# A change to a kernel

A Trainium2 kernel in raw Bass. Each change is traced through the code before it is run; then its result is given, and at the end why.

## The inputs

From the reference program:

~~~python
kernel_name = 'mk_gnn_resnorm_d2_gnn_r8_237d4e'
~~~

The reference program's inputs, by name, type and shape:

~~~text
x: float32 [6250, 128]
src: int32 [100000]
dst: int32 [100000]
edge_attr_3: float32 [100000, 3]
edge_weight: float32 [100000]
L0_gnn_W_lin: float32 [128, 128]
L0_gnn_Wf1: float32 [50, 128]
L0_gnn_bf1: float32 [128]
L0_gnn_Wf2: float32 [128, 128]
L0_gnn_bf2: float32 [128]
L0_gnn_Wm1: float32 [128, 128]
L0_gnn_bm1: float32 [128]
L0_gnn_Wm2: float32 [128, 128]
L0_gnn_bm2: float32 [128]
L1_gnn_W_up0: float32 [32, 32]
L1_gnn_W_up1: float32 [32, 32]
L1_gnn_mlp_w0: float32 [8, 64]
L1_gnn_mlp_b0: float32 [64]
L1_gnn_mlp_w1: float32 [64, 64]
L1_gnn_mlp_b1: float32 [64]
L1_gnn_mlp_w2: float32 [64, 128]
L1_gnn_mlp_b2: float32 [128]
L1_gnn_W_out0: float32 [64, 32]
L1_gnn_W_out1: float32 [64, 32]
~~~

## The kernel

This version passes the check below. Parts that the changes do not touch are left out, as marked.

~~~python
from contextlib import ExitStack
import itertools
import math
import numpy as np
import concourse.bass as bass
from concourse import mybir
F32 = mybir.dt.float32
BF16 = mybir.dt.bfloat16
I32 = mybir.dt.int32
I16 = mybir.dt.int16
ALU = mybir.AluOpType
ACT = mybir.ActivationFunctionType
AXES = mybir.AxisListType
P = 128
HALF_CHUNKS = 4
HALF = HALF_CHUNKS * P
SLOTS = 4
PAIR = 2 * HALF
WINDOW = 128
UNIT_TILES = 4
WIDE = 4
LOADS_AHEAD = 7
OUT_SLOTS = 6
# ... lines 24 to 27 left out
MUL = 32
HIDDEN = 64
AVG_DEGREE = 16.0
SPREAD = 64
# ... lines 32 to 47 left out
    def __init__(self, rel, count, counter=None):
        self.rel, self.count, self.counter = rel, count, counter or Counter()
        self.slot, self.pair_slot, self.parity = rel % SLOTS, rel // 2 % 2, rel % 2
# ... lines 51 to 56 left out
    def upto(self, back=0):
        return self.counter.value(SLOTS, self.rel + 1 - back)
# ... lines 59 to 64 left out
def wait(eng, sem, value):
    if not isinstance(value, int) or value > 0:
        eng.wait_ge(sem, value)
# ... lines 68 to 85 left out
class Unit:
    def __init__(self, rel, tiles, rows, counter=None):
        self.rel, self.tiles, self.rows, self.counter = rel, tiles, rows, counter or Counter()
        self.slot, self.wide_slot = rel % 2, rel % WIDE
        self.cols = tiles * P if rows == P else rows
    def upto(self, back=0):
        return self.counter.value(WIDE, self.rel + 1 - back)
    def uses(self, scale):
        return self.counter.value(scale, (self.rel // WIDE + 1) * scale)
    def tile(self, scale=1, plus=0):
        return self.counter.value(WIDE * UNIT_TILES * scale, self.rel * UNIT_TILES * scale + plus)
def fixed_unit(number, nodes):
    if number < 0 or number * UNIT_TILES * P >= nodes:
        return None
    left = nodes - number * UNIT_TILES * P
    tiles = min(UNIT_TILES, -(-left // P))
    assert tiles == 1 or left >= tiles * P
    return Unit(number, tiles, min(P, left))
def for_units(eng, nodes, step, behind):
    whole = nodes // (UNIT_TILES * P) // WIDE
    units = -(-nodes // (UNIT_TILES * P))
# ... lines 107 to 109 left out
    if whole > peeled:
        with eng.Fori(peeled, whole) as it:
            counter = Counter(eng, it)
            for s in range(WIDE):
                step(lambda k: Unit(s - k, UNIT_TILES, P, counter))
    for n in range(WIDE * whole, units + behind):
        step(lambda k: fixed_unit(n - k, nodes))
def each_unit(eng, nodes, step):
    def own(back):
        if back(0) is not None:
            step(back(0))
    for_units(eng, nodes, own, 0)
class Rows:
    def __init__(self, layer, engine, chunk, start, apart, rows, halves):
        self.layer, self.engine, self.chunk = layer, engine, chunk
        self.start, self.apart, self.rows = start, apart, rows
        self.first = start + apart + 2
        self.count = (halves - 2 - self.first) // apart + 1
        assert apart % 2 == 0 and apart // 2 * rows >= P
    def number(self, n):
        k, rest = divmod(n - self.first, self.apart)
        return k if rest == 0 and 0 <= k < self.count else None
    def iterations(self):
        return [(self.first + k * self.apart) // SLOTS for k in range(self.count)]
    def place(self, k):
        n = self.first + k * self.apart
        return n // 2, n % 2 * HALF + self.chunk * P
    def of_pair(self, n):
        k, rest = divmod(n - self.start, self.apart)
        if not 0 <= k < self.count:
            return None, range(0)
        return k, range(min(rest // 2 * self.rows, P), min((rest // 2 + 1) * self.rows, P))
def complete_after(edges, nodes, halves):
    whole = nodes // (UNIT_TILES * P)
    ends = [edges / HALF * math.sqrt((u + 1) * UNIT_TILES * P / nodes) for u in range(whole)]
    return [min(2 * math.ceil((e + 1.5) / 2), halves) for e in ends] + [halves]
def build(nc, x, src, dst, edge_attr, edge_weight, W_lin, Wf1, bf1, Wf2, bf2, Wm1, bm1, Wm2, bm2,
          W_up0, W_up1, mlp_w0, mlp_b0, mlp_w1, mlp_b1, mlp_w2, mlp_b2, W_out0, W_out1, out, ctx):
    nodes, chans = x.shape
    edges = src.shape[0]
    iterations = edges // (SLOTS * HALF)
    halves = iterations * SLOTS
    chunks = halves * HALF_CHUNKS
    pairs = halves // 2
    pair_chunks = PAIR // P
    tiles = -(-nodes // P)
    last_unit = -(-nodes // (UNIT_TILES * P)) - 1
    units = [fixed_unit(u, nodes) for u in range(last_unit + 1)]
    complete = complete_after(edges, nodes, halves)
# ... lines 159 to 170 stand in the diff
        return ctx.enter_context(nc.sbuf_tensor(name, shape, dt))
    def sem(name):
        return ctx.enter_context(nc.semaphore(name))
    def sems(name, n):
        return [sem(f"{name}{i}") for i in range(n)]
    h_dram = nc.dram_tensor("h_table", (nodes, P), F32).ap()
    v_dram = nc.dram_tensor("up_table", (nodes, P), F32).ap()
    near_dram = nc.dram_tensor("near_lengths", (halves, HALF), F32).ap()
    emb_dram = nc.dram_tensor("radial_embedding", (pairs, 2 * BESSEL, HALF), F32).ap()
    x_sb = sb("x_sb", [P, tiles, P])
    sums = sb("sums", [P, 2, width])
    scratch = sums[:, 1, :]
    windows_iota = sb("windows_iota", [P, all_windows * WINDOW], I16)
    iota = sb("iota", [P, WINDOW])
    ident = sb("ident", [P, P])
    ones = sb("ones", [P, 1])
# ... lines 187 to 194 left out
    Wf2_sb, Wm1_sb, Wm2_sb = (sb(n, [P, P]) for n in ("Wf2_sb", "Wm1_sb", "Wm2_sb"))
# ... lines 196 to 214 left out
    bases = sb("bases", [1, halves], I32)
# ... lines 216 to 222 left out
    sent = sb("sent", [P, SLOTS, HALF_CHUNKS, P])
# ... lines 224 to 229 left out
    msg = sb("msg", [P, 2, HALF_CHUNKS, 2 * P + MUL])
    dots = sb("dots", [P, 2, HALF_CHUNKS, 3, MUL])
    dot = sb("dot", [P, 2, HALF_CHUNKS, MUL])
    onehot = sb("onehot", [P, 2, HALF_CHUNKS, WINDOW])
# ... lines 234 to 242 left out
    unit_in = sb("unit_in", [P, WIDE, UNIT_TILES, P])
    unit_T = sb("unit_T", [P, 2, UNIT_TILES * P])
    unit_soft = [unit_in[:, q].rearrange("p t c -> p (t c)") for q in range(2)]
    unit_hid = [unit_in[:, 2 + q].rearrange("p t c -> p (t c)") for q in range(2)]
    rows_out = [h[:, q, :].rearrange("p (t c) -> p t c", c=P) for h in (h1, h2) for q in range(2)] \
        + [unit_in[:, q] for q in (2, 3)]
    stats = sb("stats", [P, 2, UNIT_TILES, 6])
    mean_var = sb("mean_var", [P, len(units), UNIT_TILES, 2])
    inverse = sb("inverse", [P, len(units), UNIT_TILES])
    inverse_all = sb("inverse_all", [P, len(units), UNIT_TILES])
    lowest, pair_no, term = (sb(n, [P, 1]) for n in ("lowest", "pair_no", "term"))
    bank = [ctx.enter_context(nc.psum_tensor(f"bank{i}", [P, HALF], F32)) for i in range(8)]
    quads = [b[:, :].rearrange("p (j c) -> p j c", j=4) for b in bank]
    filtA = [bank[i] for i in (0, 1, 6, 7)]
    filtB = quads[2:4]
    filt1 = [quads[i] for i in (1, 2, 3, 6)]
    winps = bank[4:6]
    ways = [b[:, 2 * WINDOW:2 * WINDOW + 3 * HALF_CHUNKS].rearrange("p (j c) -> p j c", c=3)
            for b in winps]
    numbers = [b[:, HALF - WINDOW:] for b in winps]
    s_const = sem("s_const")
    s_ident = sem("s_ident")
    s_cleared = sem("s_cleared")
    s_pool = sem("s_pool")
    d_rows = sems("d_rows", 4)
    s_near, d_near = sem("s_near"), sem("d_near")
    d_wlin, d_weights, d_bias = sem("d_wlin"), sem("d_weights"), sem("d_bias")
    d_x, d_bases, d_up = sems("d_x", -(-len(units) // 2)), sem("d_bases"), sem("d_up")
    d_bparts = sem("d_bparts")
    s_blocks = sem("s_blocks")
    s_dve = sem("s_dve")
    s_own = sem("s_own")
    s_wT, s_wTc = sem("s_wT"), sem("s_wTc")
    s_turn, s_turned = sem("s_turn"), sem("s_turned")
    s_weights = sem("s_weights")
    s_flag, s_fits = sem("s_flag"), sem("s_fits")
    d_emb = sems("d_emb", 2)
    s_norm = sem("s_norm")
    s_ways_turned, s_ways_copied = sem("s_ways_turned"), sem("s_ways_copied")
    s_numbers = sem("s_numbers")
    s_table, s_out = sem("s_table"), sem("s_out")
    def unit_sems(phase):
        by_dma = {"stored": sems(f"{phase}_stored", OUT_SLOTS)}
        return by_dma | {k: sem(f"{phase}_{k}") for k in
                         ("turned", "copied", "product", "ready")}
    def dense_sems(phase):
        return {k: sem(f"{phase}_{k}") for k in
                ("first", "capped", "soft_e", "soft_l", "hidden", "second", "stats", "moments",
                 "log", "inverse", "saved", "normed", "turned", "copied", "product")}
    def norm_sems(phase):
        return {k: sem(f"{phase}_{k}") for k in
                ("second", "stats", "moments", "log", "inverse", "saved")}
# ... lines 295 to 301 stand in the diff
               ("act1", "filt2", "act2", "dots", "scaled", "dot", "ways"))[layer]
        return by_dma | {k: sem(f"L{layer}_{k}") for k in
                         ("filt1", "filt", "msg", "window", "added") + own}
    L0, L1 = edge_sems(0), edge_sems(1)
    d_by_rows = {r: sems(f"d_by_rows_{r.engine}{r.layer}_", 2) for r in row_halves}
    s_placed = {r: sem(f"s_placed_{r.engine}{r.layer}") for r in row_halves}
    every = [{k: sems(f"every{n}_{k}", 2) for k in ("onehot", "window", "added")} for n in range(2)]
    def stores_of(slot):
        return 16 * (last_unit // OUT_SLOTS + (slot <= last_unit % OUT_SLOTS))
    def ways_at(h):
        return h.rel - 8 if h.counter.eng is None and 8 <= h.rel < 8 + 14 else None
    def output_bank(u):
        return quads[0 if u is units[-1] else 7]
    def rows_of_layer(layer):
        return [r for r in row_halves if r.layer == layer]
    def chunks_by_rows(layer, n):
        return [r.chunk for r in rows_of_layer(layer) if r.number(n) is not None]
    def fetch_rows(eng, engine_type, r, table, some, k):
# ... lines 320 to 324 left out
        for first in range(some[0], some[-1] + 1, 7):
            now = range(first, min(first + 7, some[-1] + 1))
# ... lines 327 to 332 left out
    def early_at(n):
        return next((u for u in early if complete[u.rel] == n), None)
    def row_tile(u, t):
        return x_sb[0:u.rows, u.rel * UNIT_TILES + t, :]
    def unit_cols(u):
        return slice(u.rel * UNIT_TILES * P, u.rel * UNIT_TILES * P + u.cols)
    def table_rows(u):
        first = u.rel * UNIT_TILES * P
        return sums[0:u.rows, 1, first:first + u.tiles * P].rearrange("p (t c) -> p t c", c=P)
# ... lines 342 to 345 left out
    def by_chunk(tile_T, h):
        columns = tile_T[:, :, :].rearrange("p a b -> p (a b)")
        return columns[:, at(h.number(HALF_CHUNKS), HALF_CHUNKS)]
    @block.gpsimd
    def _(pool):
        g = nc.gpsimd
        g.memset(ident[:], 0.0).then_inc(s_pool, 1)
        pool.wait_ge(s_pool, 1)
        g.affine_select(out=ident[:], in_=ident[:], compare_op=ALU.not_equal, fill=1.0, base=0,
# ... lines 355 to 375 left out
        for w_sb, w in ((Wf2_sb, Wf2), (Wm1_sb, Wm1), (Wm2_sb, Wm2)):
# ... lines 377 to 386 left out
        for first in range(0, width, HALF):
            g.memset(sums[:, 0, first:min(first + HALF, width)], 0.0).then_inc(s_cleared, 1)
# ... lines 389 to 392 left out
        def gather(sm, table, layer):
            for n in range(halves):
# ... lines 395 to 411 left out
    def _(sp):
# ... lines 413 to 420 left out
        def store_table(sm, table, u):
            wait(sp, sm["ready"], u.upto())
            rows = table[unit_cols(u), :]
            slot = u.rel % OUT_SLOTS
            sp.dma_start(rows.rearrange("(t p) c -> p t c", p=u.rows),
                         rows_out[slot][0:u.rows, 0:u.tiles, :]).then_inc(sm["stored"][slot], 16)
# ... lines 427 to 462 left out
        def load_basis(h):
# ... lines 464 to 466 left out
            wait(sp, L0["filt1"], read)
            for s in range(2):
                first = s * SPREAD
                sp.dma_start(basis[first:first + RADIAL, g, :],
                             wt_halves[at(h.number(1, s), 1), :].broadcast_to([RADIAL, HALF]))\
                    .then_inc(L0["r_in"][g], 16)
                sp.dma_start(basis[first + RADIAL:first + ROWS, g, :],
                             near_dram[at(h.number(1, s), 1), :].broadcast_to([BESSEL, HALF]))\
                    .then_inc(L0["r_in"][g], 16)
        def move_basis(h):
# ... lines 477 to 482 left out
            if b.real():
                g = b.pair_slot
                wait(sp, L0["basis"], b.pair_upto())
# ... lines 486 to 511 left out
        def load_embedding(h):
# ... lines 513 to 515 left out
            wait(sp, L1["filt1"], h.pair_upto(2))
            sp.dma_start(emb_in[:, g, :],
                         emb_dram[at(h.pair(), 1), :, :].rearrange("a k e -> (a k) e"))\
                .then_inc(L1["r_in"][g], 16)
        def store_units(some, ready, table, rows_of_unit, sem):
            for u in some:
                sp.wait_ge(ready, u.rel + 1)
                rows = table[unit_cols(u), :]
                sp.dma_start(rows.rearrange("(t p) c -> p t c", p=u.rows), rows_of_unit(u))\
                    .then_inc(sem, 16)
# ... lines 526 to 539 left out
    def _(act):
# ... lines 541 to 545 left out
        a.activation(W_linT[:], bank[6][:, 0:P], ACT.Copy).then_inc(s_wTc, 1)
        def copy_turned(sm, u):
            wait(act, sm["turned"], u.upto())
            wait(act, sm["product"], u.upto(2))
            a.activation(unit_T[:, u.slot, 0:u.cols], bank[u.slot][:, 0:u.cols], ACT.Copy)\
                .then_inc(sm["copied"], 1)
        def copy_product(sm, u):
            wait(act, sm["product"], u.upto())
            slot = u.rel % OUT_SLOTS
            wait(act, sm["stored"][slot], u.rel // OUT_SLOTS * 16)
# ... lines 556 to 576 left out
        def root(sm, u):
# ... lines 578 to 582 left out
            a.activation(inverse[rows, u.rel, q], inverse[rows, u.rel, q], ACT.Exp, scale=-0.5)\
                .then_inc(sm["inverse"], 1)
        def all_roots(sm):
# ... lines 586 to 589 left out
            a.activation(inverse_all[:, :, :], inverse_all[:, :, :], ACT.Exp, scale=-0.5)\
                .then_inc(sm["inverse"], 1)
        def make_basis(h):
# ... lines 593 to 595 left out
            wait(act, L0["r_in"][g], h.uses(64))
            a.activation(rows, rows, ACT.Square, bias=neg_centers[used, :])\
                .then_inc(L0["squared"], 1)
            wait(act, L0["squared"], h.pair_upto())
            a.activation(rows, rows, ACT.Exp, scale=exp_scale[used, :], bias=exp_bias[used, :])\
                .then_inc(L0["basis"], 1)
# ... lines 602 to 662 left out
        for u in served[1]:
# ... lines 664 to 666 left out
        for u in served[2]:
# ... lines 668 to 670 left out
        def layer1(h):
            place_rows(1, L1, h.rel - 2)
            if h.parity == 0 and h.real():
                g = h.pair_slot
                wait(act, L1["filt1"], h.pair_upto())
                wait(act, L1["filt2"], h.pair_upto(2))
                a.activation(h1[:, g, :], bank[0][:], ACT.Silu, bias=b0_c).then_inc(L1["act1"], 1)
            if h.parity == 1:
                b = h.before(1)
                if b.real():
                    g = b.pair_slot
                    wait(act, L1["filt2"], b.pair_upto())
                    wait(act, L1["filt"], b.upto(3))
                    a.activation(h2[:, g, :], bank[0][:], ACT.Silu, bias=b1_c)\
                        .then_inc(L1["act2"], 1)
            u = early_at(h.rel - 8)
            if u is not None:
# ... lines 688 to 696 left out
        all_roots(dense1_any)
    @block.tensor
    def _(pe):
        t_ = nc.tensor
        pe.wait_ge(s_ident, 1)
        pe.wait_ge(d_wlin, 16)
        t_.transpose(bank[6][:, 0:P], W_lin_sb[:], ident[:]).then_inc(s_wT, 1)
        turns = [0]
        def turn_rows(rows):
            if turns[0] >= 2:
                pe.wait_ge(s_turned, turns[0] - 1)
            for j, r in enumerate(rows):
                last = t_.transpose(quads[6 + turns[0] % 2][:, j, 0:pairs], r,
                                    ident[0:pairs, 0:pairs])
            last.then_inc(s_turn, 1)
# ... lines 712 to 716 left out
        def turn_unit(sm, u):
            pe.wait_ge(d_x[u.rel // 2], 16 * min(2, len(units) - u.rel // 2 * 2))
            wait(pe, sm["copied"], u.upto(2))
            for t in range(u.tiles):
                last = t_.transpose(bank[u.slot][:, t * P:t * P + u.rows], row_tile(u, t),
                                    ident[0:u.rows, 0:u.rows])
            last.then_inc(sm["turned"], 1)
        def product_unit(sm, u, weight):
            wait(pe, sm["copied"], u.upto())
            wait(pe, sm["ready"], u.upto(2))
            for t in range(u.tiles):
                last = t_.matmul(quads[2 + u.slot][0:u.rows, t, :],
                                 unit_T[:, u.slot, t * P:t * P + u.rows], weight[:],
                                 start=True, stop=True)
            last.then_inc(sm["product"], 1)
# ... lines 732 to 737 left out
                turn_all(src_f)
        product_unit(table0, units[-1], W_linT)
        pe.wait_ge(s_dve, 3)
        turn_all(rel2)
        pe.wait_ge(s_fits, 1)
        pe.wait_ge(s_const, 1)
        pe.wait_ge(s_turned, 4)
        t_.matmul(bank[6][0:1, 0:1], fits_row[:], ones[0:pairs, :], start=True, stop=True)\
            .then_inc(s_flag, 1)
        def turn_ways(part):
            c, first = part // 2, part % 2 * 4
            if part == 0:
                pe.wait_ge(d_rows[3], 16)
            wait(pe, s_ways_copied, part)
            for j in range(first, first + 4):
                last = t_.transpose(quads[3][:, j - first, 0:pairs],
# ... lines 754 to 766 stand in the diff
            b = h.before(2)
            wait(pe, sm["added"], b.upto())
            ps = winps[p][:, :].rearrange("p (k n) -> p k n", n=WINDOW)
            for k in range(outputs):
                for j in range(HALF_CHUNKS):
                    last = t_.matmul(ps[:, k, :], msg[:, p, j, k * P:(k + 1) * P],
                                     onehot[:, p, j, :], start=(j == 0),
                                     stop=(j == HALF_CHUNKS - 1))
            last.then_inc(sm["window"], 1)
        def every_window(sm, ev, h, outputs):
            p = h.parity
            first = h.number(all_windows // 2)
            with pe.Fori(1, all_windows // 2 + 1) as i:
                use = pe.snap(i + first)
                wait(pe, sm["msg"], h.upto())
                for q in range(2):
                    ps = winps[q][:, :].rearrange("p (k n) -> p k n", n=WINDOW)
                    pe.wait_ge(ev["onehot"][q], use)
                    pe.wait_ge(ev["added"][q], use)
                    for k in range(outputs):
                        for j in range(HALF_CHUNKS):
                            last = t_.matmul(ps[:, k, :], msg[:, p, j, k * P:(k + 1) * P],
                                             onehot[:, q, j, :], start=(j == 0),
                                             stop=(j == HALF_CHUNKS - 1))
                    last.then_inc(ev["window"][q], 1)
        def after(h, k):
            return Half(h.rel + k, h.count, h.counter)
        def hidden0(h):
            o = after(h, 1)
            wait(pe, L0["basis"], h.pair_upto())
            b = o.before(SLOTS)
            wait(pe, L0["soft"], b.upto())
            for part in range(2):
                cs = slice(part * HALF // 2, (part + 1) * HALF // 2)
                for q in (h, o):
                    rows = slice(q.parity * SPREAD, q.parity * SPREAD + RADIAL)
                    last = t_.matmul(filtA[q.slot][:, cs], Wf1_sb[rows, :],
                                     basis[rows, q.pair_slot, cs], start=True, stop=True,
                                     skip_group_check=True)
                    if part == 1:
                        last.then_inc(L0["filt1"], 1)
        def filter0(h):
            p = h.parity
            b = h.before(1)
# ... lines 811 to 817 stand in the diff
            b = h.before(2)
            wait(pe, L1["act2"], b.pair_upto())
            t_.matmul(bank[0][:, :], w0_sb[:], emb_in[:, g, :], start=True, stop=True)\
                .then_inc(L1["filt1"], 1)
        def second1(h):
            g = h.pair_slot
            wait(pe, L1["act1"], h.pair_upto())
            t_.matmul(bank[0][:, :], w1_sb[:], h1[:, g, :], start=True, stop=True)\
                .then_inc(L1["filt2"], 1)
        def filter1(h):
            o = after(h, 1)
            g = h.pair_slot
            b = o.before(SLOTS)
            wait(pe, L1["msg"], b.upto())
            wait(pe, L1["act2"], h.pair_upto())
            for j in range(HALF_CHUNKS):
                for q in (h, o):
                    rows = slice(q.parity * HIDDEN, (q.parity + 1) * HIDDEN)
                    t_.matmul(filt1[q.slot][:, j, :], h2[rows, g, j * P:(j + 1) * P],
                              w2_sb[rows, :], start=(j == 0), stop=False, skip_group_check=True)
            for q in (h, o):
                three = slice(q.parity * HIDDEN, q.parity * HIDDEN + 3)
                t_.matmul(filt1[q.slot], ones_bf[three, :],
                          bias3[three, 2:3, :].broadcast_to([3, HALF_CHUNKS, P]),
                          start=False, stop=True, skip_group_check=True).then_inc(L1["filt"], 1)
        def first_unit(sm, u, out_bank):
# ... lines 844 to 864 stand in the diff
            for t in range(u.tiles):
                last = t_.matmul(out_quads[0:u.rows, t, :],
                                 unit_T[:, u.slot, t * P:t * P + u.rows], W_up_sb[:],
                                 start=True, stop=True)
            last.then_inc(sm["product"], 1)
        def layer0(h):
            if ways_at(h) is not None and ways_at(h) < 6:
                turn_ways(ways_at(h))
            if h.parity == 0 and h.real():
                hidden0(h)
            b = h.before(5)
            if b.real():
                window_sums(L0, b, 1)
            b = h.before(3)
            if b.real():
                filter0(b)
            u = early_at(h.rel - 7)
            if u is not None:
                wait(pe, s_rows, u.upto(1))
# ... lines 884 to 889 stand in the diff
                turn_new(dense0, u, bank[3])
            u = early_at(h.rel - 12)
            if u is not None and u is not early[-1]:
# ... lines 893 to 911 stand in the diff
                turn_new(dense0_any, u, bank[0])
# ... lines 913 to 926 stand in the diff
                wait(pe, dense1_any["saved"], u.upto())
        def layer1(h):
            if h.parity == 0 and h.real():
                hidden1(h)
            b = h.before(1)
            if h.parity == 1 and b.real():
                second1(b)
            b = h.before(3)
            if b.parity == 0 and b.real():
                filter1(b)
            b = h.before(5)
            if b.real():
                window_sums(L1, b, 2)
            u = early_at(h.rel - 6)
            if u is not None:
                wait(pe, s_done, u.upto(1))
                output_unit(dense1, u, output_bank(u))
        def layer0_any(h):
# ... lines 945 to 950 left out
            every_window(L0, every[0], h, 1)
        def layer1_any(h):
# ... lines 953 to 956 left out
            every_window(L1, every[1], h, 2)
# ... lines 958 to 973 left out
        with pe.If(flag):
            all_halves(iterations, layer1, 5)
            wait(pe, s_done, len(early))
# ... lines 977 to 982 left out
    def _(dve):
# ... lines 984 to 989 left out
        turned = [0]
        def copy_turn(tile_T):
            for j in (0, 4):
                turned[0] += 1
                dve.wait_ge(s_turn, turned[0])
                v.tensor_copy(tile_T[:, :, j:j + 4].rearrange("p g j -> p j g"),
                              quads[6 + (turned[0] - 1) % 2][:, :, 0:pairs]).then_inc(s_turned, 1)
        for w_sb in (w0_sb, w1_sb, W_up_sb, W_outA, W_outB):
            last = v.memset(w_sb[:], 0.0)
        last.then_inc(s_blocks, 1)
# ... lines 1000 to 1005 left out
        v.tensor_tensor(rel_f, d3, d3[:, :, 0:1].broadcast_to([pairs, 2, HALF]),
                        ALU.subtract).then_inc(s_dve, 1)
        dve.wait_ge(d_rows[2], 16)
        then(v.tensor_scalar(beyond, wt_rows, 1.0, FAR, ALU.is_gt, ALU.mult))
# ... lines 1010 to 1070 left out
        def add_window(sm, h, outputs, base):
# ... lines 1072 to 1074 left out
            wait(dve, sm["added"], b.upto())
            here = sums[:, 0:outputs, at(base, WINDOW)]
            v.tensor_tensor(here, here, ps[:, 0:outputs, :], ALU.add).then_inc(sm["added"], 1)
        def cap0(h):
            p = h.parity
            b = h.before(2)
            wait(dve, L0["soft"], b.upto())
            wait(dve, L0["filt1"], h.upto())
            v.tensor_scalar(soft[:, p, :], filtA[h.slot][:, :], bf1_c, EXP_CAP, ALU.add, ALU.min)\
                .then_inc(L0["capped"], 1)
        def soft0(h):
            p = h.parity
            b = h.before(2)
            wait(dve, L0["filt"], b.upto())
            wait(dve, L0["logged"], h.upto())
            v.scalar_tensor_tensor(out=hid[:, p, :], in0=filtA[h.slot][:, :], scalar=bf1_s,
                                   in1=soft[:, p, :], op0=ALU.add, op1=ALU.max)\
                .then_inc(L0["soft"], 1)
        def rows_there(layer, sm, h):
            last = h.counter.start * SLOTS + h.rel
            fewer = sum(len(chunks_by_rows(layer, n)) for n in range(h.slot, last + 1, SLOTS))
            wait(dve, sm["landed"][h.slot],
# ... lines 1097 to 1100 left out
        def msg0(h):
            p = h.parity
            wait(dve, L0["filt"], h.upto())
            rows_there(0, L0, h)
            b = h.before(2)
            wait(dve, L0["window"], b.upto())
            v.tensor_tensor(msg[:, p, :, 0:P], filtB[0], sent[:, h.slot], ALU.mult)\
                .then_inc(L0["msg"], 1)
        def msg1(h):
            p = h.parity
            filt = filt1[h.slot].rearrange("p j (i m) -> p j i m", m=MUL)
# ... lines 1112 to 1115 left out
            v.tensor_copy(ways[p], dirT[:, :, :, :].rearrange("p a b c -> p (a b) c")
                          [:, at(h.number(HALF_CHUNKS), HALF_CHUNKS), :])\
                .then_inc(L1["ways"], 1)
            wait(dve, L1["ways"], h.upto())
            rows_there(1, L1, h)
            v.tensor_tensor(dots[:, p], vec, dirs, ALU.mult).then_inc(L1["dots"], 1)
            wait(dve, L1["filt"], h.upto())
            b = h.before(2)
            wait(dve, L1["window"], b.upto())
            scaled = msg[:, p, :, :].rearrange("p j (q m) -> p j q m", m=MUL)[:, :, 0:9:8, :]
            v.tensor_tensor(scaled, filt[:, :, 0:2, :],
                            rows[:, :, 0:MUL].rearrange("p j (a m) -> p j a m", a=1)
                            .broadcast_to([P, HALF_CHUNKS, 2, MUL]), ALU.mult)\
                .then_inc(L1["scaled"], 1)
            wait(dve, L1["dots"], h.upto())
            v.tensor_reduce(dot[:, p], dots[:, p].rearrange("p j c m -> p j m c"), AXES.X, ALU.add)\
                .then_inc(L1["dot"], 1)
            v.tensor_tensor(msg[:, p, :, MUL:P].rearrange("p j (c m) -> p j c m", m=MUL), vec,
                            filt[:, :, 2:3, :].broadcast_to(cube), ALU.mult)
            wait(dve, L1["scaled"], h.upto())
            v.tensor_tensor(msg[:, p, :, P + MUL:2 * P].rearrange("p j (c m) -> p j c m", m=MUL),
                            msg[:, p, :, 2 * P:].rearrange("p j (a m) -> p j a m", a=1)
                            .broadcast_to(cube), dirs, ALU.mult)
            wait(dve, L1["dot"], h.upto())
            v.tensor_tensor(msg[:, p, :, P:P + MUL], filt[:, :, 3, :], dot[:, p], ALU.mult)\
                .then_inc(L1["msg"], 1)
        def loop_layer(step, lag):
            def load_bases(first, n):
                if n <= 0:
                    return []
                _, values = nc.values_load_multi_w_load_instructions(
                    bases[0:1, at(first, n)], engines=[mybir.EngineType.DVE], min_val=0,
# ... lines 1148 to 1150 left out
            for first in range(-lag, count, SLOTS):
                values = load_bases(max(first, 0), min(first + SLOTS, count) - max(first, 0))
                for i in range(first, min(first + SLOTS, count)):
                    step(Half(i + lag, count), values[i - max(first, 0)] if i >= 0 else None)
        def copy_way(part):
            c, first = part // 2, part % 2 * 4
            dve.wait_ge(s_ways_turned, part + 1)
            v.tensor_copy(dirT[:, :, first:first + 4, c].rearrange("p g j -> p j g"),
                          quads[3][:, :, 0:pairs]).then_inc(s_ways_copied, 1)
# ... lines 1160 to 1164 left out
        def unit_directions():
# ... lines 1166 to 1168 left out
            for first in (0, some):
                then(v.reciprocal(bank[3][:, 0:some], norm[:, first:first + some]))
                three = dir_columns[:, 3 * first:3 * (first + some)]\
                    .rearrange("p (e c) -> p e c", c=3)
                then(v.tensor_tensor(three, three,
                                     bank[3][:, 0:some].rearrange("p (e a) -> p e a", a=1)
                                     .broadcast_to([P, some, 3]), ALU.mult))
        def output_weights():
# ... lines 1177 to 1179 left out
            for k, w_sb in enumerate((W_outA, W_outB)):
                v.tensor_scalar(w_sb[0:MUL, 0:MUL], W_out_in[0:MUL, k, :], out_scale, None,
                                ALU.mult)
                for c in range(3):
                    cs = slice(MUL * (c + 1), MUL * (c + 2))
                    last = v.tensor_scalar(w_sb[cs, MUL + c:P:3], W_out_in[cs, k, :],
                                           out_scale * (root3 if k else 1.0), None, ALU.mult)
            last.then_inc(s_weights, 1)
        def cap_unit(sm, u, source):
            wait(dve, sm["first"], u.upto())
            v.tensor_scalar(unit_soft[u.slot][:, 0:u.cols], source[:, 0:u.cols], bm1_c, EXP_CAP,
                            ALU.add, ALU.min).then_inc(sm["capped"], 1)
        def max_unit(sm, u, source):
            wait(dve, sm["soft_l"], u.upto())
            wait(dve, sm["second"], u.upto(2))
            v.scalar_tensor_tensor(out=unit_hid[u.slot][:, 0:u.cols], in0=source[:, 0:u.cols],
                                   scalar=bm1_s, in1=unit_soft[u.slot][:, 0:u.cols], op0=ALU.add,
                                   op1=ALU.max).then_inc(sm["hidden"], 1)
        def statistics(sm, u, source):
            rows = slice(0, u.rows)
            wait(dve, sm["second"], u.upto())
            for t in range(u.tiles):
                last = v.bn_stats(stats[rows, u.slot, t, :], source[rows, t, :])
            last.then_inc(sm["stats"], 1)
            wait(dve, sm["stats"], u.upto())
            for t in range(u.tiles):
                last = v.bn_aggr(mean_var[rows, u.rel, t, :], stats[rows, u.slot, t, :])
            last.then_inc(sm["moments"], 1)
        def normalise(u, source, scales, signal):
            rows = slice(0, u.rows)
            for t in range(u.tiles):
                last = v.tensor_scalar(row_tile(u, t), source(t), mean_var[rows, u.rel, t, 0:1],
                                       scales[rows, u.rel, t:t + 1], ALU.subtract, ALU.mult)
            last.then_inc(signal, 1)
        def normed_unit(u, source):
            wait(dve, dense0["inverse"], u.upto())
            normalise(u, lambda t: source[0:u.rows, t, :], inverse, dense0["normed"])
        def copy_turned(sm, u, source):
            wait(dve, sm["turned"], u.upto())
            wait(dve, sm["product"], u.upto(2))
            v.tensor_copy(unit_T[:, u.slot, 0:u.cols], source[:, 0:u.cols]).then_inc(sm["copied"], 1)
        def copy_rows(sm, u, source):
            wait(dve, sm["product"], u.upto())
            v.tensor_scalar(table_rows(u), source[0:u.rows, 0:u.tiles, :], 1.0 / math.sqrt(MUL),
                            None, ALU.mult).then_inc(s_rows, 1)
        def clear_sums(u):
            end = width if u is units[-1] else u.rel * UNIT_TILES * P + u.cols
            v.memset(sums[:, 0, u.rel * UNIT_TILES * P:end], 0.0)
        def save_unit(sm, u, source):
            v.tensor_copy(x_sb[0:u.rows, u.rel * UNIT_TILES:u.rel * UNIT_TILES + u.tiles, :],
# ... lines 1230 to 1249 stand in the diff
            copy_rows(dense0, b, quads[6])
            copy_rows(dense0, c, quads[7])
            for u in units:
                dve.sem_inc(dense0_any["moments"], 1)
            for u in late:
                clear_sums(u)
        def units_any():
            output_weights()
            dve.wait_ge(dense0["soft_l"], len(early))
            dve.wait_ge(dense0["inverse"], len(early))
            for u in units:
                cap_unit(dense0_any, u, bank[0])
                max_unit(dense0_any, u, bank[0])
                if u is served[0][-1]:
                    for _ in late:
                        dve.sem_inc(dense0["capped"], 1)
                    dve.wait_ge(dense0["soft_l"], len(units))
                if u is served[1][-1]:
                    for _ in late:
                        dve.sem_inc(dense0["moments"], 1)
                    dve.wait_ge(dense0["inverse"], len(units))
                statistics(dense0_any, u, quads[6])
                save_unit(dense0_any, u, quads[6])
            dve.wait_ge(dense0_any["inverse"], 1)
            for u in units:
                dve.wait_ge(dense0_any["saved"], len(units))
                normalise(u, lambda t: row_tile(u, t), inverse_all, dense0_any["normed"])
                copy_turned(dense0_any, u, bank[0])
                copy_rows(dense0_any, u, quads[6])
                clear_sums(u)
        def done_unit(u, source):
            wait(dve, dense1["inverse"], u.upto())
            normalise(u, lambda t: source[0:u.rows, t, :], inverse, s_done)
        def outputs_any():
            dve.wait_ge(dense1["inverse"], len(units))
            for u in units:
                statistics(dense1_any, u, quads[6])
                save_unit(dense1_any, u, quads[6])
            dve.wait_ge(dense1_any["inverse"], 1)
            dve.wait_ge(dense1_any["saved"], len(units))
            for u in units:
                normalise(u, lambda t: row_tile(u, t), inverse_all, s_done)
        def layer0(h, base):
            if ways_at(h) is not None and 1 <= ways_at(h) < 7:
# ... lines 1294 to 1303 left out
            if b4.real():
                one_hots(b4, L0)
                msg0(b4)
            if b6.real():
                add_window(L0, b6, 1, base)
            if b2.real():
                soft0(b2)
            u = early_at(h.rel - 8)
            if u is not None:
                cap_unit(dense0, u, bank[3])
            u = early_at(h.rel - 9)
            if u is not None:
                assert h.rel < halves + 3
                max_unit(dense0, u, bank[3])
                clear_sums(u)
            if h.rel == halves + 3:
                for u in served[0]:
                    dve.sem_inc(dense0_any["capped"], 1)
            u = early_at(h.rel - 10)
# ... lines 1323 to 1329 stand in the diff
                copy_turned(dense0, u, bank[3])
            u = early_at(h.rel - 13)
            if u is not None and u is not early[-1]:
                copy_rows(dense0, u, quads[3])
        def layer1(h, base):
            b4, b6 = h.before(4), h.before(6)
            if b6.real():
                add_window(L1, b6, 2, base)
            if b4.real():
                one_hots(b4, L1)
                msg1(b4)
            u = early_at(h.rel - 7)
            if u is not None:
                statistics(dense1, u, output_bank(u))
            u = early_at(h.rel - 9)
            if u is not None:
                done_unit(u, output_bank(u))
        def finish1():
# ... lines 1348 to 1351 left out
            for u in units:
                dve.sem_inc(dense1_any["moments"], 1)
        def every_window(sm, ev, h, outputs):
            first = h.number(all_windows // 2)
            targets = by_chunk(dstT, h)
            def hots(i, q):
                lo = i * (2 * WINDOW) + (q - 2) * WINDOW
                v.tensor_tensor(onehot[:, q],
                                targets.rearrange("p (j a) -> p j a", a=1)
                                .broadcast_to([P, HALF_CHUNKS, WINDOW]),
                                windows_iota[:, bass.ds(lo, WINDOW)]
                                .rearrange("p (a n) -> p a n", a=1)
                                .broadcast_to([P, HALF_CHUNKS, WINDOW]), ALU.is_equal)\
                    .then_inc(ev["onehot"][q], 1)
            with dve.Fori(1, all_windows // 2 + 1) as i:
                use = dve.snap(i + first)
# ... lines 1368 to 1371 left out
                for q in range(2):
                    ps = winps[q][:, :].rearrange("p (k n) -> p k n", n=WINDOW)
                    here = sums[:, 0:outputs, bass.ds(i * (2 * WINDOW) + (q - 2) * WINDOW, WINDOW)]
                    dve.wait_ge(ev["window"][q], more)
                    v.tensor_tensor(here, here, ps[:, 0:outputs, :], ALU.add)\
                        .then_inc(ev["added"][q], 1)
            dve.sem_inc(sm["window"], 1)
            dve.wait_ge(ev["added"][1], h.number(all_windows // 2, all_windows // 2 + 1))
            dve.sem_inc(sm["added"], 1)
        def layer0_any(h):
# ... lines 1382 to 1391 left out
            every_window(L0, every[0], h, 1)
        def layer1_any(h):
            msg1(h)
            every_window(L1, every[1], h, 2)
# ... lines 1396 to 1404 left out
        with dve.Else():
            steps[0] = own_steps
            copy_turn(dstT)
            for k in range(all_windows):
                last = v.tensor_scalar(windows_iota[:, k * WINDOW:(k + 1) * WINDOW], iota[:],
                                       float(k * WINDOW), None, ALU.add)
            then(last)
            for u in early:
                dve.sem_inc(dense0["capped"], 1)
                dve.sem_inc(dense0["moments"], 1)
            for q in range(2):
                dve.sem_inc(every[0]["window"][q], 1)
                dve.sem_inc(every[0]["added"][q], 1)
# ... lines 1418 to 1421 left out
        v.memset(sums[:, 1, :], 0.0)
        dve.wait_ge(dense0_any["inverse"], 1)
# ... lines 1424 to 1427 left out
        with dve.Else():
            for u in units:
                dve.sem_inc(dense1["moments"], 1)
            for q in range(2):
                dve.sem_inc(every[1]["window"][q], 1)
                dve.sem_inc(every[1]["added"][q], 1)
# ... lines 1434 to 1463 left out
~~~

## The check

Each version is built for the chip and then run in the instruction-level simulator with its race detector on. The run must end, and the outputs must be finite and agree with the reference within bounds. A version can fail by a data race, a semaphore race, a deadlock, NaN or inf, wrong values, a read of memory that it has not written, or a refusal by the build. The simulator fills memory that was never written with NaN and refuses most reads of bytes that still belong to an earlier tile.

## Change 1, to the kernel above

~~~diff
--- before.py
+++ after.py
@@ -159,12 +159,13 @@
     early = [u for u in units if complete[u.rel] < halves]
     late = units[len(early):]
     assert len(early) >= 2 and len(late) == 2
-    served = units[:4], units[4:7], units[7:]
+    served = units[:2], units[2:5], units[5:]
     assert 7 < len(early)
     width = tiles * P + P
     all_windows = width // WINDOW
     row_halves = [Rows(0, "sp", 3, 16, 22, 12, halves),
-                  Rows(1, "sp", 3, 16, 22, 12, halves),
+                  Rows(0, "act", 2, 16, 32, 8, halves),
+                  Rows(1, "sp", 3, 16, 18, 15, halves),
                   Rows(1, "act", 2, 16, 20, 13, halves)]
     assert chans == P and pairs <= P and all_windows % 2 == 0
     def sb(name, shape, dt=F32):
@@ -295,7 +296,7 @@
     table0 = unit_sems("tab0")
     dense0, dense0_any = dense_sems("den0"), dense_sems("any0")
     dense1, dense1_any = norm_sems("den1"), norm_sems("any1")
-    s_rows, s_done = sem("s_rows"), sem("s_done")
+    s_rows, s_done, s_tiles = sem("s_rows"), sem("s_done"), sem("s_tiles")
     def edge_sems(layer):
         by_dma = {"r_in": sems(f"L{layer}_r_in", 2), "landed": sems(f"L{layer}_landed", SLOTS)}
         own = (("squared", "basis", "capped", "exped", "logged", "soft"),
@@ -754,13 +755,15 @@
                                     attr[:, j * P * 3 + c:((j + 1) * P - 1) * 3 + c + 1:3],
                                     ident[0:pairs, 0:pairs])
             last.then_inc(s_ways_turned, 1)
-        def products(out_bank, n_tiles, rows, lhs, weight, which):
-            for j in range(n_tiles):
-                t_.matmul(out_bank[0:rows, j, :], lhs(j), weight, start=(j == 0), stop=False,
-                          skip_group_check=True)
+        def bias_onto(out_bank, n_tiles, rows, which, start, stop):
             return t_.matmul(out_bank[0:rows, 0:n_tiles, :], ones_bf[0:3, 0:rows],
                              bias3[0:3, which:which + 1, :].broadcast_to([3, n_tiles, P]),
-                             start=False, stop=True, skip_group_check=True)
+                             start=start, stop=stop, skip_group_check=True)
+        def products(out_bank, n_tiles, rows, lhs, weight, start, stop):
+            for j in range(n_tiles):
+                last = t_.matmul(out_bank[0:rows, j, :], lhs(j), weight, start=start and j == 0,
+                                 stop=stop and j == n_tiles - 1, skip_group_check=True)
+            return last
         def window_sums(sm, h, outputs):
             p = h.parity
             wait(pe, sm["msg"], h.upto())
@@ -811,7 +814,8 @@
             wait(pe, L0["msg"], b.upto())
             wait(pe, L0["soft"], h.upto())
             products(filtB[0], HALF_CHUNKS, P, lambda j: hid[:, p, j * P:(j + 1) * P],
-                     Wf2_sb[:], 0).then_inc(L0["filt"], 1)
+                     Wf2_sb[:], True, False)
+            bias_onto(filtB[0], HALF_CHUNKS, P, 0, False, True).then_inc(L0["filt"], 1)
         def hidden1(h):
             g = h.pair_slot
             wait(pe, L1["r_in"][g], h.uses(16))
@@ -844,21 +848,30 @@
             wait(pe, L0["added"], complete[u.rel] if sm is dense0 else halves)
             t_.matmul(out_bank[:, 0:u.cols], Wm1_sb[:], sums[:, 0, unit_cols(u)],
                       start=True, stop=True).then_inc(sm["first"], 1)
-        def add_features(out_quads, u):
-            return t_.matmul(out_quads[0:u.rows, 0:u.tiles, :], ident[0:u.rows, 0:u.rows],
-                             x_sb[0:u.rows, u.rel * UNIT_TILES:u.rel * UNIT_TILES + u.tiles, :],
-                             start=False, stop=True, skip_group_check=True)
+        def features(out_quads, u):
+            t_.matmul(out_quads[0:u.rows, 0:u.tiles, :], ident[0:u.rows, 0:u.rows],
+                      x_sb[0:u.rows, u.rel * UNIT_TILES:u.rel * UNIT_TILES + u.tiles, :],
+                      start=True, stop=False, skip_group_check=True)
+        def ahead_of_second(u, out_quads):
+            features(out_quads, u)
+            bias_onto(out_quads, u.tiles, u.rows, 1, False, False)
         def second_unit(sm, u, out_quads):
             wait(pe, sm["hidden"], u.upto())
             products(out_quads, u.tiles, u.rows,
-                     lambda t: unit_hid[u.slot][:, t * P:t * P + u.rows], Wm2_sb[:], 1)
-            add_features(out_quads, u).then_inc(sm["second"], 1)
+                     lambda t: unit_hid[u.slot][:, t * P:t * P + u.rows], Wm2_sb[:], False, True)\
+                .then_inc(sm["second"], 1)
         def turn_new(sm, u, out_bank):
             wait(pe, sm["normed"], u.upto())
             for t in range(u.tiles):
                 last = t_.transpose(out_bank[:, t * P:t * P + u.rows], row_tile(u, t),
                                     ident[0:u.rows, 0:u.rows])
             last.then_inc(sm["turned"], 1)
+        def turn_tiles(u, out_bank):
+            for t in range(u.tiles):
+                pe.wait_ge(s_tiles, t + 1)
+                last = t_.transpose(out_bank[:, t * P:t * P + u.rows], row_tile(u, t),
+                                    ident[0:u.rows, 0:u.rows])
+            last.then_inc(dense0["turned"], 1)
         def up_unit(sm, u, out_quads):
             wait(pe, sm["copied"], u.upto())
             pe.wait_ge(d_up, 16 * 21)
@@ -884,6 +897,7 @@
                 first_unit(dense0, u, bank[3])
             u = early_at(h.rel - 9)
             if u is not None:
+                ahead_of_second(u, quads[3])
                 second_unit(dense0, u, quads[3])
             u = early_at(h.rel - 11)
             if u is not None and u is not early[-1]:
@@ -893,19 +907,22 @@
                 up_unit(dense0, u, quads[3])
         def finish0():
             a, b, c = early[-1], late[0], late[1]
+            turn_new(dense0, a, bank[3])
             first_unit(dense0, b, bank[0])
             first_unit(dense0, c, bank[1])
-            turn_new(dense0, a, bank[3])
+            up_unit(dense0, a, quads[3])
+            ahead_of_second(b, quads[6])
+            ahead_of_second(c, quads[7])
             second_unit(dense0, b, quads[6])
             second_unit(dense0, c, quads[7])
-            up_unit(dense0, a, quads[3])
-            turn_new(dense0, b, bank[0])
+            turn_tiles(b, bank[0])
             turn_new(dense0, c, bank[1])
             up_unit(dense0, b, quads[6])
             up_unit(dense0, c, quads[7])
         def units_any():
             for u in units:
                 first_unit(dense0_any, u, bank[0])
+                ahead_of_second(u, quads[6])
                 second_unit(dense0_any, u, quads[6])
                 wait(pe, dense0_any["saved"], u.upto())
             for u in units:
@@ -913,14 +930,16 @@
                 up_unit(dense0_any, u, quads[6])
                 wait(pe, s_rows, u.upto())
         def output_unit(sm, u, out_quads):
+            features(out_quads, u)
             wait(pe, L1["added"], complete[u.rel] if sm is dense1 else halves)
             pe.wait_ge(s_weights, 2)
             for t in range(u.tiles):
                 first = (u.rel * UNIT_TILES + t) * P
                 for k, w in enumerate((W_outA, W_outB)):
-                    t_.matmul(out_quads[0:u.rows, t, :], sums[:, k, first:first + u.rows], w[:],
-                              start=(t == k == 0), stop=False, skip_group_check=True)
-            add_features(out_quads, u).then_inc(sm["second"], 1)
+                    last = t_.matmul(out_quads[0:u.rows, t, :], sums[:, k, first:first + u.rows],
+                                     w[:], start=False, stop=t == u.tiles - 1 and k == 1,
+                                     skip_group_check=True)
+            last.then_inc(sm["second"], 1)
         def outputs_any():
             for u in units:
                 output_unit(dense1_any, u, quads[6])
@@ -1230,20 +1249,24 @@
                           source[0:u.rows, 0:u.tiles, :]).then_inc(sm["saved"], 1)
         def finish0():
             a, b, c = early[-1], late[0], late[1]
+            copy_turned(dense0, a, bank[3])
             dve.wait_ge(dense0_any["soft_l"], len(served[0]))
             cap_unit(dense0, b, bank[0])
             cap_unit(dense0, c, bank[1])
-            normed_unit(a, quads[3])
+            copy_rows(dense0, a, quads[3])
             max_unit(dense0, b, bank[0])
             max_unit(dense0, c, bank[1])
             dve.wait_ge(dense0["hidden"], len(units))
             for u in served[1] + served[2]:
                 dve.sem_inc(dense0_any["capped"], 1)
-            copy_turned(dense0, a, bank[3])
             statistics(dense0, b, quads[6])
             statistics(dense0, c, quads[7])
-            copy_rows(dense0, a, quads[3])
-            normed_unit(b, quads[6])
+            dve.wait_ge(dense0["inverse"], b.rel + 1)
+            for t in range(b.tiles):
+                v.tensor_scalar(row_tile(b, t), quads[6][0:b.rows, t, :],
+                                mean_var[0:b.rows, b.rel, t, 0:1], inverse[0:b.rows, b.rel, t:t + 1],
+                                ALU.subtract, ALU.mult).then_inc(s_tiles, 1)
+            dve.sem_inc(dense0["normed"], 1)
             normed_unit(c, quads[7])
             copy_turned(dense0, b, bank[0])
             copy_turned(dense0, c, bank[1])
@@ -1323,7 +1346,7 @@
             if u is not None:
                 statistics(dense0, u, quads[3])
             u = early_at(h.rel - 11)
-            if u is not None and u is not early[-1]:
+            if u is not None:
                 normed_unit(u, quads[3])
             u = early_at(h.rel - 12)
             if u is not None and u is not early[-1]:
~~~

### Trace

1. Hunks, in order.
 - `served` is re-split from 4/3/rest to 2/3/rest.
 - `row_halves` gains `Rows(0, "act", 2, 16, 32, 8, halves)`, and the layer 1 sp rows become 18 apart, 15 rows.
 - A new semaphore `s_tiles` is made.
 - `products` is split into `bias_onto` and `products`, with explicit start/stop.
 - `filter0` calls both on `filtB[0]`, bank 2.
 - `add_features` becomes `features` (start=True). New `ahead_of_second` issues features plus bias. `second_unit` keeps only the Wm2 products after the `hidden` wait. `turn_tiles` is new.
 - PE `layer0` calls `ahead_of_second(u, quads[3])`, bank 3.
 - PE `finish0` is reordered, with ahead calls on banks 6 and 7.
 - `units_any` makes an ahead call on bank 6.
 - `output_unit` puts features before its waits.
 - DVE `finish0` is reordered, with per-tile `s_tiles` increments.
 - DVE `layer0` normalises the last early unit as well.

2. Rows. The constructor asserts an even `apart` and `apart // 2 * rows >= P`. 32/2*8 = 128 and 18/2*15 = 135, so both hold. The first served halves are 16+32+2 = 50 and 16+18+2 = 36. Whether ACT's `layer0` places rows is in left-out lines and cannot be settled here.

3. `served`. In the fast path DVE increments `dense0_any["capped"]` once per unit of `served[0]` (2), then `finish0` waits `soft_l` for `len(served[0])` = 2, and adds one for each of `served[1] + served[2]`. The total is still len(units). In `units_any` the markers are `served[0][-1]` (unit 1) and `served[1][-1]` (unit 4). The ACT loops iterate the same tuples. The counts agree.

4. `filter0`. `products(..., True, False)` starts at j = 0 and continues with start False. Then the bias arrives with start False, stop True and carries the `filt` increment. That is the same sequence of matmuls as before. The Trainium skill's PSUM page says the first matmul clears the written-bits of the bank, so j = 1..3 overwrite and the bias adds. No difference.

5. New accumulation order of the second product. `features` writes `[0:u.rows, 0:u.tiles, :]` with start, the bias adds, and `products(False, True)` adds to each tile. All columns the products touch were written by features, so the sum is the same three terms. The operands keep their memories: ident and x_sb in SBUF, output in PSUM. As arithmetic it holds. What remains is when features may first write the bank.

6. PE `layer0`, early unit u with complete[u] = c. Step c+7 issues `first_unit(dense0, u, bank[3])`, writing the Wm1 product to bank 3. DVE step c+8 runs `cap_unit(dense0, u, bank[3])`, reading bank 3. DVE step c+9 runs `max_unit(dense0, u, bank[3])`, whose `in0=source[:, 0:u.cols]` reads bank 3 again, then increments `hidden`. PE step c+9 now runs `ahead_of_second(u, quads[3])`, where `quads[3]` is a rearranged view of `bank[3]`. The old version's first write of that bank came after `wait(pe, sm["hidden"], u.upto())`. Now that wait stands inside `second_unit`, after `features` and the bias have been issued.

7. Question: does some other PE wait, earlier in step n = c+9, already imply that `max_unit` has finished? The candidates, with real halves:
 - `hidden0` (n even) waits `soft` of half n+1-4 = n-3, made by DVE at step n-1 (`soft0(b2)`).
 - `window_sums` of half n-5 waits `msg` of n-5 (DVE step n-1) and `added` of n-7 (DVE step n-1).
 - `filter0` of half n-3 waits `msg` of n-4 and `soft` of n-3. `msg0(b4)` of n-4 is DVE step n, the latest of these.

 Inside DVE step n the order is `msg0(b4)`, `add_window`, `soft0`, `cap_unit` for n-8, then `max_unit` for n-9. So the strongest PE wait is met before `max_unit` is even issued. `cap_unit` of this unit, at step n-1, is covered. `max_unit` is not.

8. Trial with numbers: c = 10, n = 19. PE waits msg of half 15, issues the four Wf2 matmuls and bias into bank 2, and goes straight to `features(quads[3], u)`. DVE after msg of half 15 must still do add_window of half 13, soft0 of half 17, and then `max_unit`, itself waiting `soft_l` from ACT. Nothing holds PE back for it. PE writes bank 3 over the Wm1 product that DVE still has to read or is reading. The `u.upto(2)` waits and the `s_rows` wait concern earlier units. ACT increments no semaphore PE waits on after `max_unit`.

9. Consequence: an unordered TensorE write against a VectorE read of the same bank and partitions. The Trainium skill's PSUM page states that such a pair is not arbitrated and that the hardware raises a collision error. If the write lands first, max also takes wrong data. The shape holds for unit 0 and every later early unit, each using bank 3.

10. Other places. `units_any`: the first product is on bank 0 and the ahead on bank 6, with PE held by `wait(pe, dense0_any["saved"], u.upto())` of the previous unit, so there is no shared bank. `finish0`: banks 6 and 7 follow `first_unit` on 0 and 1, whose wait `L0["added"]` to halves puts every earlier soft0 reader behind. `turn_tiles`: the `s_tiles` counts 1..4 match the waits t+1, and bank 0's max reader is behind `second_unit(b)`'s `hidden` wait. `sem_inc(dense0["normed"], 1)` may fire early, but only c's `turn_new` waits on later values, and it needs c's own increment.

11. `output_unit` in layer 1: `features` on bank 7 stands after `wait(pe, s_done, u.upto(1))`, so the previous unit's reader is done. Filters there use banks 1, 2, 3, 6 and 0. No conflict with bank 7. The last unit's bank 0 was drained by act2, which `filter1` already awaited.

12. DVE range. The assert `h.rel < halves + 3` at c+9 bounds c to at most halves-7, so step c+11 is at most halves+4. That lies inside the loop, which ends at halves+5.

13. Weighing: the row-placement lines are unseen. The bank 3 overwrite rests on printed lines and occurs for the first early unit in the fast path. The race detector is expected to report PE's features write against DVE's `max_unit` read; wrong values would only come behind it.

Verdict before the run: it fails with a data race (chance of passing: 5 in 100).

### Result

The version failed with a data race.

~~~text
PsumBankConflict: PSUM bank conflict (core 0): PE WRITE(bank3) and the earlier DVE READ(bank3) both use PSUM bank 3, partitions 0-31, and nothing orders them: the earlier instruction is DVE instruction #405 and engine PE is only synchronized with DVE instructions through #402.
Prior Instruction I-46967 : DVE TensorScalarPtr wait:S[den0_soft_l]>=1 out=[dt.float32@unit_in_set+1024:[[2048, 128], [1, 512]]] in=[dt.float32@bank3_set:[[512, 128], [1, 512]], dt.float32@cols_set+3:[[6, 128], [1, 1]], dt.float32@unit_in_set:[[2048, 128], [1, 512]]] op0=AluOpType.add reverse0=False op1=AluOpType.max reverse1=False apply_transpose=False is_tensor_scalar_addr=False is_scalar_tensor_tensor=True is_tensor_tensor_scan=False negate_second_output=False  update:S[den0_hidden]++1
Current Instruction I-37403 :  PE Matmult out=[dt.float32@bank3_set:[[512, 128], [1, 512]]] in=[dt.float32@x_sb_set:[[6272, 128], [1, 512]], dt.float32@ident_set:[[128, 128], [1, 128]]] start_tensor_calc=True stop_tensor_calc=False tile_size=(128, 128) tile_position=(0, 0) 
~~~

## Trying a fix

Steps 6 to 9 found this fault. The DVE READ(bank3), instruction #405, is `max_unit` waiting `den0_soft_l` and raising `den0_hidden`; PE's write is `features`, ordered only through #402. The repair needs the `hidden` wait before `ahead_of_second` on bank 3.

~~~diff
--- before.py
+++ after.py
@@ -898,4 +898,5 @@
             u = early_at(h.rel - 9)
             if u is not None:
+                wait(pe, dense0["hidden"], u.upto())
                 ahead_of_second(u, quads[3])
                 second_unit(dense0, u, quads[3])
~~~

The wait counts the increment carried by `max_unit`, so its read of bank 3 ends before `features` writes there. The same wait stood at this point of the step before the change, so it adds no cycle of waits. Banks 6 and 7 are drained before their ahead calls by the `added` wait in `first_unit`. The main risk is the new ACT rows of layer 0, whose placing is left out of the print and may hide a second fault. Chance of passing: 85 in 100.

The patched version passed the check.

The run confirms the ordering by a full pass, though not on a chip. The patch cures the fault. It gives up running features and bias ahead of `max_unit` for early units; `finish0`, `units_any` and `output_unit` keep their early issue. In `units_any` the forecast's `added` wait covers bank 6 only for the first unit; later units rely on `wait(pe, dense0_any["saved"], u.upto())`. No run tested the ACT rows alone.

## Why change 1 failed

The deciding rule comes from the Trainium skill's PSUM page: a TensorE write and a VectorE read of one bank and quadrant must be ordered, because the chip does not arbitrate. An overlap raises `PSUM_COLLISION` and can return wrong data, so the kernel could go wrong on a chip too (not run).

Before the change, `products` made the next write of the bank, and it stood behind the `hidden` wait in `second_unit`.

The trace in hindsight. The prediction before the run was right, by the true cause. Steps 6 and 7 decided it: one found the write moved ahead of its wait, the other found no other PE wait that covers the read.

The result settles the bank 3 doubt. Step 2 left the placing of the ACT rows to left-out lines. Step 10 rests `units_any` on the `saved` wait of the previous unit and concludes that no bank is shared, but all its units share bank 6 and the first has no previous unit; there the `added` wait in `first_unit` covers the bank. Step 11 tested `output_unit` on banks 7 and 0 but not on bank 6, which `outputs_any` uses. There, the `msg` wait in PE's `every_window` comes before the first unit's `features` and covers `msg1`'s read of `filt1`; `saved` orders the later units. The failing run settles neither point. The patched version passed with both left as they were.

To carry over. When accumulating matmuls are moved ahead of the group that used to open a PSUM bank, check that the new first write still stands behind some wait that covers the bank's last reader. Count which producer instructions the consumer's remaining waits really cover.
